# A change to a kernel

A Trainium2 kernel in Tile for eight cores. Each change is traced through the code before it is run; then its result is given, and at the end why.

## The inputs

From the reference program:

~~~python
kernel_name = 'mk_rec_standalone_d1_rec_c916c6'
_drawn_inputs = setup_float32
def setup_float32(seed: int = 0):
    np.random.seed(seed)
    _w = jnp.asarray
    def _rec_inputs():
        import jax
        import jax.numpy as jnp
        _rk = jax.random.key(0)
        r_embedded_features = -0.000611745 + 1.00059 * jax.random.normal(jax.random.fold_in(_rk, 1), (1024, 39, 16), jnp.float32)
        return r_embedded_features
    r_embedded_features = _rec_inputs()
    def _L0_rec_setup():
        import jax, jax.numpy as jnp
        import numpy as np
        B, F0, D = (4096, 39, 16)
        CIN = [128, 128, 128]
        def _cin_layer(X0, Xi, W, b):
            H = W.shape[0]
            F0_, Fi = (X0.shape[1], Xi.shape[1])
            Wr = W.reshape(H, F0_, Fi)
            return jnp.einsum('hjk,bjd,bkd->bhd', Wr, X0, Xi) + b[None, :, None]
        key = jax.random.key(0)
        ks = jax.random.split(key, 4)
        x = jax.random.normal(ks[0], (B, F0, D), dtype=jnp.float32)
        fields = [F0] + CIN
        inp = {'embedded_features': x}
        for i in range(len(CIN)):
            cin = F0 * fields[i]
            cout = fields[i + 1]
            kw = jax.random.fold_in(ks[1], i)
            inp[f'W{i}'] = jax.random.normal(kw, (cout, cin), dtype=jnp.float32) / np.sqrt(cin)
            inp[f'b{i}'] = jnp.zeros((cout,), dtype=jnp.float32)
        return inp
    _L0_rec_all = _L0_rec_setup()
    _L0_rec_in = {k: v for k, v in _L0_rec_all.items() if k in ('W0', 'b0', 'W1', 'b1', 'W2', 'b2', )}
    del _L0_rec_all
    return {
        "r_embedded_features": r_embedded_features,
        "L0_rec_W0": _L0_rec_in["W0"],
        "L0_rec_b0": _L0_rec_in["b0"],
        "L0_rec_W1": _L0_rec_in["W1"],
        "L0_rec_b1": _L0_rec_in["b1"],
        "L0_rec_W2": _L0_rec_in["W2"],
        "L0_rec_b2": _L0_rec_in["b2"],
    }
def setup_float32(seed=0):
    import zlib
    import numpy as np
    out = dict(_drawn_inputs(seed))
    spreads = {'L0_rec_b0': (0.0, 0.1), 'L0_rec_b1': (0.0, 0.1), 'L0_rec_b2': (0.0, 0.1)}
    factors = {}
    for name, (base, spread) in spreads.items():
        noise = np.random.default_rng([zlib.crc32(name.encode()), seed]).standard_normal(out[name].shape)
        drawn = base * np.exp(spread * noise) if base else spread * noise
        out[name] = jnp.asarray(drawn.astype(out[name].dtype))
    for name, factor in factors.items():
        out[name] = (out[name] * factor).astype(out[name].dtype)
    return out
def setup_inputs():
    return {k: jnp.asarray(v).astype(jnp.bfloat16) for k, v in setup_float32(0).items()}
~~~

## The kernel

This version passes the check below.

~~~python
import concourse.bass as bass
from concourse import mybir
from concourse.masks import make_identity
BF = mybir.dt.bfloat16
F32 = mybir.dt.float32
ACTF = mybir.ActivationFunctionType
MULT = mybir.AluOpType.mult
ADD = mybir.AluOpType.add
AXX = mybir.AxisListType.X
F = 39
D = 16
H = 128
P = 128
NB = [16, 32, 32, 32, 16]
NC = len(NB)
B0 = [sum(NB[:c]) for c in range(NC)]
BL = B0[-1]
XR = 59
def input_shard_spec():
    return {"r_embedded_features": (("core_a", "core_b", "hbm"), None, None)}
def view(ap, dims, off=0, parts=None, p0=0):
    p = ap.ap[0]
    return bass.AP(ap.tensor, ap.offset + p0 * p[0] + off, [[p[0], parts or p[1]]] + [list(x) for x in dims])
def kernel(tc, ins, outs):
    nc = tc.nc
    x0 = ins["r_embedded_features"]
    w0, w1, w2 = (ins["L0_rec_W%d" % i] for i in range(3))
    b0, b1, b2 = (ins["L0_rec_b%d" % i] for i in range(3))
    out = outs[0]
    with (
        tc.tile_pool(name="const", bufs=1) as cst,
        tc.tile_pool(name="zp", bufs=3) as zp,
        tc.tile_pool(name="bp", bufs=2) as bp,
        tc.tile_pool(name="ps", bufs=2, space=bass.MemoryType.PSUM) as ps,
        tc.tile_pool(name="ps1", bufs=1, space=bass.MemoryType.PSUM) as ps1,
        tc.tile_pool(name="dr", bufs=1, space=bass.MemoryType.DRAM) as dr,
    ):
        def ctile(shape, dt, name):
            return cst.tile(shape, dt, name=name)
        xn = ctile([P, XR, D], BF, "xn")
        wb = ctile([P, 58, F], BF, "wb")
        w1n = ctile([P, F * H], BF, "w1n")
        w2n = ctile([P, F * H], BF, "w2n")
        bb = ctile([P, 3], BF, "bb")
        b2r = ctile([1, H], BF, "b2r")
        w0v = w0[:, :].rearrange("h (j k) -> h j k", j=F)
        nc.sync.dma_start(out=xn[:, 0:F, :], in_=x0[:, :, :])
        nc.scalar.dma_start(out=xn[:, F:XR, :], in_=x0[:, 0:XR - F, :])
        nc.sync.dma_start(out=wb[:, 0:F, :], in_=w0v)
        nc.scalar.dma_start(out=wb[:, F:58, :], in_=w0v[:, 0:58 - F, :])
        ident = ctile([P, P], BF, "ident")
        make_identity(nc, ident[:])
        nc.sync.dma_start(out=w1n[:, 36 * H:39 * H], in_=w1[:, 36 * H:39 * H])
        nc.sync.dma_start(out=w1n[:, 0:12 * H], in_=w1[:, 0:12 * H])
        for i, b in enumerate((b0, b1, b2)):
            nc.gpsimd.dma_start(out=bb[:, i:i + 1], in_=b[:].unsqueeze(1))
        nc.gpsimd.dma_start(out=b2r[:], in_=b2[:].unsqueeze(0))
        sel = ctile([XR, 8, 3, F], BF, "sel")
        nc.vector.tensor_copy(out=sel[:, 7, :, :], in_=view(ident[:], [[0, 3], [1, F]], 0, parts=XR))
        nc.vector.tensor_copy(out=sel[:, 0:7, :, :], in_=view(ident[:], [[3, 7], [1, 3], [1, F]], 0, parts=XR))
        rsel = ctile([P, 4, 4, 32], BF, "rsel")
        for r in range(4):
            nc.vector.tensor_copy(out=rsel[:, r, :, :], in_=view(ident[:], [[0, 4], [4, 32]], r))
        ones = ctile([1, P], BF, "ones")
        nc.vector.memset(ones[:], 16.0)
        mask = ctile([P, 8], F32, "mask")
        nc.vector.tensor_reduce(out=mask[:], in_=ident[:].rearrange("p (b d) -> p b d", d=D), axis=AXX, op=ADD)
        xq = ctile([P, 16, 40], BF, "xq")
        nc.vector.memset(xq[:, :, 39:40], 1.0)
        xt = ctile([XR, 2048], BF, "xt")
        xs = dr.tile([XR, 2048], BF, name="xs")
        tps = []
        for half in range(2):
            tp = ps.tile([XR, 8, P], BF, name="tp", tag="t")
            for d in range(8):
                nc.tensor.transpose(tp[:, d, :], xn[:, :, half * 8 + d], ident[:])
            tps.append(tp)
        def xt_evac(eng, half, ba, bb_):
            dst = xt[:, ba * D:bb_ * D].rearrange("p (b d) -> p d b", d=D)[:, half * 8:half * 8 + 8, :]
            src = tps[half][:, :, ba:bb_]
            if eng == 0:
                nc.scalar.copy(out=dst, in_=src)
            else:
                nc.vector.tensor_copy(out=dst, in_=src)
        e0 = NB[0]
        xt_evac(0, 0, 0, e0)
        xt_evac(0, 1, 0, e0)
        nc.sync.dma_start(out=xs[:, 0:e0 * D], in_=xt[:, 0:e0 * D])
        wa = ctile([P, F, 58], BF, "wa")
        nc.vector.tensor_copy(out=wa[:, :, F:58], in_=wb[:, 0:F, 0:58 - F])
        nc.vector.tensor_copy(out=wa[:, 0:20, 0:F], in_=wb[:, 0:20, :])
        nc.scalar.copy(out=wa[:, 20:F, 0:F], in_=wb[:, 20:F, :])
        nc.vector.memset(view(wb[:], [[F + 1, F]]), 0.0)
        ws = ctile([P, 7, 3, F], BF, "ws")
        w0t = ctile([117, 7, H], BF, "w0t")
        def w0_add(a, b):
            ns = 3 if b < 7 else 2
            nc.vector.tensor_tensor(out=ws[:, a:b, 0:ns, :], in0=view(wa[:], [[3, b - a], [1, ns], [59, F]], 3 * a),
                                    in1=view(wb[:], [[3 * F, b - a], [F, ns], [F + 1, F]], 3 * F * a), op=ADD)
        def w0_tr(a, b):
            tpw = ps.tile([117, 4, H], BF, name="tpw", tag="t")
            m = 117 if b < 7 else 78
            for t in range(a, b):
                nc.tensor.transpose(tpw[0:m, t - a, :], view(ws[:], [[1, m]], t * 117), ident[:])
            nc.scalar.copy(out=w0t[0:m, a:b, :], in_=tpw[0:m, 0:b - a, :])
        ar = ctile([117, 2048], BF, "ar")
        xsv = xs[:, :]
        XW = xsv.ap[0][0]
        def xsrc(dims, off):
            return bass.AP(xsv.tensor, xsv.offset + off, [list(x) for x in dims])
        def load_bt(c):
            n, o = NB[c] * D, B0[c] * D
            bt = bp.tile([117, 7, n], BF, name="bt", tag="bt")
            for s in range(3):
                nt = 7 if s < 2 else 6
                nc.sync.dma_start(out=bt[s * F:(s + 1) * F, 0:nt, :], in_=xsrc([[XW, F], [3 * XW, nt], [1, n]], o + s * XW))
            return bt
        def load_xr_nat(c):
            n, o = NB[c] * D, B0[c] * D
            xr = bp.tile([P, 12, n], BF, name="xr", tag="xr")
            nc.sync.dma_start(out=xr[:, 9:12, :], in_=xsrc([[0, 128], [XW, 3], [1, n]], o + 36 * XW))
            return xr
        def load_xr(c, xr, ga, gb, eng=None):
            n, o = NB[c] * D, B0[c] * D
            for j in range(4):
                (eng or nc.sync).dma_start(out=xr[32 * j:32 * j + 32, ga:gb, :],
                                           in_=xsrc([[0, 32], [4 * XW, gb - ga], [1, n]], o + (4 * ga + j) * XW))
        x1 = ctile([P, 2048], BF, "x1")
        bf = ctile([P, 3], F32, "bf")
        def l1_mm(acc, z, m, a, b):
            for t in range(a, b):
                nc.tensor.matmul(acc[:], lhsT=w0t[0:m, t, :], rhs=z[0:m, t - a, :], start=(t == 0), stop=(t == 6))
        def l1_first():
            c, n, o = 0, NB[0] * D, 0
            acc = ps1.tile([P, n], F32, name="acc1", tag="acc1")
            sp = []
            ap_ = ps.tile([117, n], F32, name="selp", tag="g")
            nc.tensor.matmul(ap_[:], lhsT=view(sel[:], [[1, 117]], 7 * 117), rhs=xt[:, 0:n], start=True, stop=True)
            nc.scalar.copy(out=ar[:, 0:n], in_=ap_[:])
            for q in range(4):
                a, b = 2 * q, min(2 * q + 2, 7)
                m = 117 if b < 7 else 78
                bq = ps.tile([117, 2, n], F32, name="selp", tag=("acc2", "g")[q % 2])
                for t in range(a, b):
                    nc.tensor.matmul(bq[0:m, t - a, :], lhsT=view(sel[:], [[1, m]], t * 117), rhs=xt[:, 0:n],
                                     start=True, stop=True)
                z = zp.tile([117, 2, n], BF, name="z0", tag="z")
                nc.vector.tensor_tensor(out=z[0:m, 0:b - a, :], in0=bq[0:m, 0:b - a, :],
                                        in1=view(ar[:], [[0, b - a], [1, n]], 0, parts=m), op=MULT)
                sp.append((z, m, a, b))
                if q == 0:
                    w0_add(0, 4)
                    w0_add(4, 6)
                    w0_add(6, 7)
            w0_tr(0, 4)
            w0_tr(4, 6)
            w0_tr(6, 7)
            for z, m, a, b in sp:
                l1_mm(acc, z, m, a, b)
            nc.scalar.activation(out=x1[:, 0:n], in_=acc[:], func=ACTF.Identity, bias=bf[:, 0:1])
            xk = bp.tile([P, 4, n], BF, name="xk", tag="xk")
            for h in range(2):
                rp = ps.tile([P, 2, n], F32, name="rp", tag="g")
                for r in range(2):
                    nc.tensor.matmul(rp[:, r, :], lhsT=view(rsel[:], [[1, 128]], (2 * h + r) * 128), rhs=x1[:, 0:n],
                                     start=True, stop=True)
                nc.scalar.copy(out=xk[:, 2 * h:2 * h + 2, :], in_=rp[:])
            return xk
        def layer1(c, bt):
            n, o = NB[c] * D, B0[c] * D
            acc = ps1.tile([P, n], F32, name="acc1", tag="acc1")
            for a, b in ((0, 6), (6, 7)):
                m = 117 if b < 7 else 78
                z = zp.tile([P, b - a, n], BF, name="z", tag="z")
                nc.vector.tensor_tensor(out=z[0:m, :, :], in0=bt[0:m, a:b, :],
                                        in1=view(ar[:], [[0, b - a], [1, n]], o, parts=m), op=MULT)
                l1_mm(acc, z, m, a, b)
            nc.scalar.activation(out=x1[:, o:o + n], in_=acc[:], func=ACTF.Identity, bias=bf[:, 0:1])
            xd = dr.tile([P, n], BF, name="xd%d" % c)
            nc.sync.dma_start(out=xd[:, :], in_=x1[:, o:o + n])
            xk = bp.tile([P, 4, n], BF, name="xk", tag="xk")
            for j in range(4):
                nc.sync.dma_start(out=xk[32 * j:32 * j + 32, :, :], in_=xd[:, :].rearrange("(q r) n -> q r n", r=4))
            return xk
        w1t = ctile([P, F, H], BF, "w1t")
        w2t = ctile([P, F, H], BF, "w2t")
        def prep_w(dst, i0, srcs):
            for q in range(0, len(srcs), 8):
                n = min(8, len(srcs) - q)
                tpw = ps.tile([P, 8, H], BF, name="tpw2", tag="t")
                for i in range(n):
                    nc.tensor.transpose(tpw[:, i, :], srcs[q + i], ident[:])
                nc.scalar.copy(out=dst[:, i0 + q:i0 + q + n, :], in_=tpw[:, 0:n, :])
        def w1g(g):
            return [view(w1n[:], [[4, 128]], 4 * g * H + r) for r in range(4)]
        x2 = ctile([P, 2048], BF, "x2")
        x2t = ctile([P, 16, P], BF, "x2t")
        G = ctile([P, 40, P], BF, "G")
        def l2_nat(c, acc, xr):
            n, o = NB[c] * D, B0[c] * D
            z = zp.tile([P, 3, n], BF, name="z", tag="z")
            nc.vector.tensor_tensor(out=z[:], in0=xr[:, 9:12, :], in1=view(x1[:], [[0, 3], [1, n]], o), op=MULT)
            for i in range(3):
                nc.tensor.matmul(acc[:], lhsT=w1t[:, 36 + i, :], rhs=z[:, i, :], start=(i == 0), stop=False)
        def l2_unit(c, acc, xr, xk, r, ga, gb, last=False):
            n = NB[c] * D
            z = zp.tile([P, gb - ga, n], BF, name="z", tag="z")
            nc.vector.tensor_tensor(out=z[:], in0=xr[:, ga:gb, :], in1=view(xk[:], [[0, gb - ga], [1, n]], r * n), op=MULT)
            for g in range(ga, gb):
                nc.tensor.matmul(acc[:], lhsT=w1t[:, 4 * g + r, :], rhs=z[:, g - ga, :], start=False,
                                 stop=(last and g == gb - 1))
        def l2_end(c, acc):
            n, o = NB[c] * D, B0[c] * D
            nc.scalar.activation(out=x2[:, o:o + n], in_=acc[:], func=ACTF.Identity, bias=bf[:, 1:2])
        bd = ctile([P, 16, 8, 40], BF, "bd")
        def prep_bd():
            tpx = ps.tile([P, 16, 40], BF, name="tpx", tag="t")
            for t in range(16):
                nc.tensor.transpose(tpx[:, t, 0:F], xt[0:F, t * 128:(t + 1) * 128], ident[0:F, 0:F])
            nc.scalar.copy(out=xq[:, :, 0:F], in_=tpx[:, :, 0:F])
            for b in range(8):
                nc.scalar.activation(out=bd[:, :, b, :], in_=xq[:], func=ACTF.Copy, scale=mask[:, b:b + 1])
        def gram(c):
            nt, t0 = NB[c] // 8, B0[c] // 8
            tpx = ps.tile([P, nt, P], BF, name="tpg", tag="t")
            for i in range(nt):
                nc.tensor.transpose(tpx[:, i, :], x2[:, (t0 + i) * 128:(t0 + i + 1) * 128], ident[:])
            nc.scalar.copy(out=x2t[:, t0:t0 + nt, :], in_=tpx[:])
            for i in range(nt):
                t = t0 + i
                gp = ps.tile([P, 8, 40], F32, name="gp", tag="g")
                nc.tensor.matmul(gp[:], lhsT=x2t[:, t, :], rhs=bd[:, t, :, :], start=True, stop=True)
                dst = G[:, :, t * 8:t * 8 + 8].rearrange("p j b -> p b j")
                if c == NC - 1 and i % 2 == 1:
                    nc.vector.tensor_copy(out=dst, in_=gp[:])
                else:
                    nc.scalar.copy(out=dst, in_=gp[:])
        def gather(src, w, name):
            every = ctile([P, 8, w], BF, name)
            with tc.collective(replica_groups=[list(range(8))], shared_outs=[every[:]], sems=1) as cc:
                (recv,) = cc.sems
                inc = cc.remote_dma_broadcast_einops(every[:], src, remote_sem=recv, repeat="R p f -> S p R f")
                cc.wait_inc(recv, inc, acquire=[every[:]])
            return every
        outv = out[:, :].rearrange("(r b) h -> b r h", r=8)
        xr = {0: load_xr_nat(0)}
        load_xr(0, xr[0], 0, 3, nc.scalar)
        nc.vector.tensor_copy(out=bf[:], in_=bb[:])
        xk = {0: l1_first()}
        prep_w(w1t, 36, [view(w1n[:], [[1, 128]], j * H) for j in (36, 37, 38)])
        prep_w(w1t, 0, w1g(0) + w1g(1))
        prep_w(w1t, 8, w1g(2))
        nc.sync.dma_start(out=w1n[:, 12 * H:24 * H], in_=w1[:, 12 * H:24 * H])
        load_xr(0, xr[0], 3, 6)
        for half in range(2):
            xt_evac(half, half, e0, P)
        nc.sync.dma_start(out=xs[:, e0 * D:2048], in_=xt[:, e0 * D:2048])
        nc.sync.dma_start(out=w1n[:, 24 * H:36 * H], in_=w1[:, 24 * H:36 * H])
        load_xr(0, xr[0], 6, 9)
        acc = ps.tile([P, NB[0] * D], F32, name="acc2", tag="acc2")
        l2_nat(0, acc, xr[0])
        for r in range(4):
            l2_unit(0, acc, xr[0], xk[0], r, 0, 3)
        prep_w(w1t, 12, w1g(3) + w1g(4))
        prep_w(w1t, 20, w1g(5))
        for s in range(3):
            nc.sync.dma_start(out=ar[s * F:(s + 1) * F, e0 * D:2048], in_=xsrc([[XW, F], [1, 2048 - e0 * D]], e0 * D))
        bt = load_bt(1)
        for r in range(4):
            l2_unit(0, acc, xr[0], xk[0], r, 3, 6)
        prep_w(w1t, 24, w1g(6) + w1g(7))
        prep_w(w1t, 32, w1g(8))
        xr[1] = load_xr_nat(1)
        load_xr(1, xr[1], 0, 9)
        xk[1] = layer1(1, bt)
        for r in range(4):
            l2_unit(0, acc, xr[0], xk[0], r, 6, 9, r == 3)
        l2_end(0, acc)
        prep_bd()
        bt = load_bt(2)
        nc.sync.dma_start(out=w2n[:], in_=w2[:, :])
        w2s = [view(w2n[:], [[1, 128]], j * H) for j in range(F)]
        for c in range(1, NC):
            acc = ps.tile([P, NB[c] * D], F32, name="acc2", tag="acc2")
            l2_nat(c, acc, xr[c])
            l2_unit(c, acc, xr[c], xk[c], 0, 0, 9)
            gram(c - 1)
            if c + 1 < NC:
                xr[c + 1] = load_xr_nat(c + 1)
                load_xr(c + 1, xr[c + 1], 0, 9)
                xk[c + 1] = layer1(c + 1, bt)
                if c + 2 < NC:
                    bt = load_bt(c + 2)
            if c == NC - 1:
                rb = ctile([P, 2, H], BF, "rb")
                nc.vector.memset(rb[96:P, :, :], 0.0)
                r2p = ps1.tile([P, H], F32, name="r2p", tag="res")
                nc.tensor.matmul(r2p[0:BL, :], lhsT=ones[:, 0:BL], rhs=b2r[:], start=True, stop=False)
                for j in range(F):
                    nc.tensor.matmul(r2p[0:BL, :], lhsT=G[:, j, 0:BL], rhs=w2t[:, j, :], start=False, stop=(j == F - 1))
                nc.scalar.copy(out=rb[0:BL, 1, :], in_=r2p[0:BL, :])
                r1p = ps1.tile([P, H], F32, name="r1p", tag="res")
                nc.tensor.matmul(r1p[0:BL, :], lhsT=G[:, 39, 0:BL], rhs=ident[:], start=True, stop=True)
                nc.scalar.copy(out=rb[0:BL, 0, :], in_=r1p[0:BL, :])
                eb = gather(rb[:].rearrange("p l h -> p (l h)"), 2 * H, "eb")
                nc.sync.dma_start(out=outv[0:BL, :, H:3 * H], in_=eb[0:BL, :, :])
            l2_unit(c, acc, xr[c], xk[c], 1, 0, 9)
            if c == 1:
                prep_w(w2t, 0, w2s)
            l2_unit(c, acc, xr[c], xk[c], 2, 0, 9)
            if c == NC - 2:
                r0p = ps1.tile([P, H], F32, name="r0p", tag="res")
                for d in range(D):
                    nc.tensor.matmul(r0p[:], lhsT=view(x1[:], [[D, 128]], d), rhs=ident[:], start=(d == 0), stop=(d == D - 1))
                r0 = ctile([P, H], BF, "r0")
                nc.scalar.copy(out=r0[:], in_=r0p[:])
                ea = gather(r0[:], H, "ea")
                nc.sync.dma_start(out=outv[:, :, 0:H], in_=ea[:])
            if c < NC - 1:
                l2_unit(c, acc, xr[c], xk[c], 3, 0, 9, True)
            else:
                l2_unit(c, acc, xr[c], xk[c], 3, 0, 5)
                l2_unit(c, acc, xr[c], xk[c], 3, 5, 7)
                l2_unit(c, acc, xr[c], xk[c], 3, 7, 9, True)
            l2_end(c, acc)
        c = NC - 1
        gram(c)
        nb = NB[c]
        rc = ctile([P, 2, nb], BF, "rc")
        nc.vector.tensor_copy(out=rc[:, 0, :], in_=G[:, 39, BL:P])
        b2x = ctile([P, 1], F32, "b2x")
        nc.scalar.mul(out=b2x[:], in_=bf[:, 2:3], mul=16.0)
        rp = ps1.tile([P, nb], F32, name="rl", tag="res")
        for j in range(F):
            nc.tensor.matmul(rp[:], lhsT=w2t[:, j, :], rhs=G[:, j, BL:P], start=(j == 0), stop=(j == F - 1))
        nc.scalar.activation(out=rc[:, 1, :], in_=rp[:], func=ACTF.Identity, bias=b2x[:])
        ec = gather(rc[:].rearrange("p l b -> p (l b)"), 2 * nb, "ec")
        fin = ctile([8 * nb, 2, H], BF, "fin")
        fp = ps.tile([8 * nb, 2, H], BF, name="fp", tag="t")
        ecc = ctile([P, 2, 8, nb], BF, "ecc")
        nc.vector.tensor_copy(out=ecc[:], in_=ec[:].rearrange("p r (l b) -> p l r b", l=2))
        for l in range(2):
            nc.tensor.transpose(fp[:, l, :], ecc[:, l, :, :].rearrange("p r b -> p (r b)"), ident[:])
        nc.scalar.copy(out=fin[:], in_=fp[:])
        for r in range(8):
            (nc.sync if r % 2 else nc.scalar).dma_start(
                out=out[r * P + BL:(r + 1) * P, H:3 * H], in_=fin[r * nb:(r + 1) * nb, :, :].rearrange("b l h -> b (l h)"))
~~~

## The check

Each version is built for the chip and then run in the instruction-level simulator with its race detector on. The run must end, and the outputs must be finite and agree with the reference within bounds. A version can fail by a data race, a semaphore race, a deadlock, NaN or inf, wrong values, a read of memory that it has not written, or a refusal by the build. The simulator fills memory that was never written with NaN and refuses most reads of bytes that still belong to an earlier tile. Tile gives a tile its slot at its first write; tiles of one tag take their slots in the order in which the code first writes them, while other ready work may be reordered; a deadlock over slots is found when the kernel is built.

## Change 1, to the kernel above

~~~diff
--- before.py
+++ after.py
@@ -1,3 +1,4 @@
+from contextlib import ExitStack
 import concourse.bass as bass
 from concourse import mybir
 from concourse.masks import make_identity
@@ -6,6 +7,7 @@
 ACTF = mybir.ActivationFunctionType
 MULT = mybir.AluOpType.mult
 ADD = mybir.AluOpType.add
+ET = mybir.EngineType
 AXX = mybir.AxisListType.X
 F = 39
 D = 16
@@ -34,7 +36,9 @@
         tc.tile_pool(name="ps", bufs=2, space=bass.MemoryType.PSUM) as ps,
         tc.tile_pool(name="ps1", bufs=1, space=bass.MemoryType.PSUM) as ps1,
         tc.tile_pool(name="dr", bufs=1, space=bass.MemoryType.DRAM) as dr,
+        ExitStack() as ms,
     ):
+        ms.enter_context(tc.manual_schedule(engines={ET.PE, ET.DVE, ET.Activation, ET.SP}))
         def ctile(shape, dt, name):
             return cst.tile(shape, dt, name=name)
         xn = ctile([P, XR, D], BF, "xn")
@@ -44,29 +48,32 @@
         bb = ctile([P, 3], BF, "bb")
         b2r = ctile([1, H], BF, "b2r")
         w0v = w0[:, :].rearrange("h (j k) -> h j k", j=F)
+        def load_w1(a, b):
+            nc.sync.dma_start(out=w1n[:, a * H:b * H], in_=w1[:, a * H:b * H])
         nc.sync.dma_start(out=xn[:, 0:F, :], in_=x0[:, :, :])
         nc.scalar.dma_start(out=xn[:, F:XR, :], in_=x0[:, 0:XR - F, :])
         nc.sync.dma_start(out=wb[:, 0:F, :], in_=w0v)
         nc.scalar.dma_start(out=wb[:, F:58, :], in_=w0v[:, 0:58 - F, :])
         ident = ctile([P, P], BF, "ident")
         make_identity(nc, ident[:])
-        nc.sync.dma_start(out=w1n[:, 36 * H:39 * H], in_=w1[:, 36 * H:39 * H])
-        nc.sync.dma_start(out=w1n[:, 0:12 * H], in_=w1[:, 0:12 * H])
         for i, b in enumerate((b0, b1, b2)):
             nc.gpsimd.dma_start(out=bb[:, i:i + 1], in_=b[:].unsqueeze(1))
         nc.gpsimd.dma_start(out=b2r[:], in_=b2[:].unsqueeze(0))
+        load_w1(36, 39)
+        load_w1(0, 12)
+        load_w1(12, 24)
         sel = ctile([XR, 8, 3, F], BF, "sel")
         nc.vector.tensor_copy(out=sel[:, 7, :, :], in_=view(ident[:], [[0, 3], [1, F]], 0, parts=XR))
         nc.vector.tensor_copy(out=sel[:, 0:7, :, :], in_=view(ident[:], [[3, 7], [1, 3], [1, F]], 0, parts=XR))
         rsel = ctile([P, 4, 4, 32], BF, "rsel")
         for r in range(4):
             nc.vector.tensor_copy(out=rsel[:, r, :, :], in_=view(ident[:], [[0, 4], [4, 32]], r))
-        ones = ctile([1, P], BF, "ones")
-        nc.vector.memset(ones[:], 16.0)
         mask = ctile([P, 8], F32, "mask")
         nc.vector.tensor_reduce(out=mask[:], in_=ident[:].rearrange("p (b d) -> p b d", d=D), axis=AXX, op=ADD)
         xq = ctile([P, 16, 40], BF, "xq")
         nc.vector.memset(xq[:, :, 39:40], 1.0)
+        ones = ctile([1, P], BF, "ones")
+        nc.vector.memset(ones[:], 16.0)
         xt = ctile([XR, 2048], BF, "xt")
         xs = dr.tile([XR, 2048], BF, name="xs")
         tps = []
@@ -87,9 +94,8 @@
         xt_evac(0, 1, 0, e0)
         nc.sync.dma_start(out=xs[:, 0:e0 * D], in_=xt[:, 0:e0 * D])
         wa = ctile([P, F, 58], BF, "wa")
+        nc.vector.tensor_copy(out=wa[:, :, 0:F], in_=wb[:, 0:F, :])
         nc.vector.tensor_copy(out=wa[:, :, F:58], in_=wb[:, 0:F, 0:58 - F])
-        nc.vector.tensor_copy(out=wa[:, 0:20, 0:F], in_=wb[:, 0:20, :])
-        nc.scalar.copy(out=wa[:, 20:F, 0:F], in_=wb[:, 20:F, :])
         nc.vector.memset(view(wb[:], [[F + 1, F]]), 0.0)
         ws = ctile([P, 7, 3, F], BF, "ws")
         w0t = ctile([117, 7, H], BF, "w0t")
@@ -98,11 +104,18 @@
             nc.vector.tensor_tensor(out=ws[:, a:b, 0:ns, :], in0=view(wa[:], [[3, b - a], [1, ns], [59, F]], 3 * a),
                                     in1=view(wb[:], [[3 * F, b - a], [F, ns], [F + 1, F]], 3 * F * a), op=ADD)
         def w0_tr(a, b):
-            tpw = ps.tile([117, 4, H], BF, name="tpw", tag="t")
+            tpw = ps1.tile([117, 4, H], BF, name="tpw", tag="res")
             m = 117 if b < 7 else 78
             for t in range(a, b):
                 nc.tensor.transpose(tpw[0:m, t - a, :], view(ws[:], [[1, m]], t * 117), ident[:])
             nc.scalar.copy(out=w0t[0:m, a:b, :], in_=tpw[0:m, 0:b - a, :])
+        bf = ctile([P, 3], F32, "bf")
+        w0_add(0, 4)
+        w0_add(4, 6)
+        w0_add(6, 7)
+        nc.vector.tensor_copy(out=bf[:], in_=bb[:])
+        b2x = ctile([P, 1], F32, "b2x")
+        nc.vector.tensor_scalar_mul(out=b2x[:], in0=bf[:, 2:3], scalar1=16.0)
         ar = ctile([117, 2048], BF, "ar")
         xsv = xs[:, :]
         XW = xsv.ap[0][0]
@@ -125,8 +138,18 @@
             for j in range(4):
                 (eng or nc.sync).dma_start(out=xr[32 * j:32 * j + 32, ga:gb, :],
                                            in_=xsrc([[0, 32], [4 * XW, gb - ga], [1, n]], o + (4 * ga + j) * XW))
+        w1t = ctile([P, F, H], BF, "w1t")
+        w2t = ctile([P, F, H], BF, "w2t")
+        def prep_w(dst, i0, srcs):
+            for q in range(0, len(srcs), 8):
+                n = min(8, len(srcs) - q)
+                tpw = ps.tile([P, 8, H], BF, name="tpw2", tag="t")
+                for i in range(n):
+                    nc.tensor.transpose(tpw[:, i, :], srcs[q + i], ident[:])
+                nc.scalar.copy(out=dst[:, i0 + q:i0 + q + n, :], in_=tpw[:, 0:n, :])
+        def w1g(g):
+            return [view(w1n[:], [[4, 128]], 4 * g * H + r) for r in range(4)]
         x1 = ctile([P, 2048], BF, "x1")
-        bf = ctile([P, 3], F32, "bf")
         def l1_mm(acc, z, m, a, b):
             for t in range(a, b):
                 nc.tensor.matmul(acc[:], lhsT=w0t[0:m, t, :], rhs=z[0:m, t - a, :], start=(t == 0), stop=(t == 6))
@@ -144,17 +167,17 @@
                 for t in range(a, b):
                     nc.tensor.matmul(bq[0:m, t - a, :], lhsT=view(sel[:], [[1, m]], t * 117), rhs=xt[:, 0:n],
                                      start=True, stop=True)
-                z = zp.tile([117, 2, n], BF, name="z0", tag="z")
+                z = ctile([117, 2, n], BF, "z0%d" % q)
                 nc.vector.tensor_tensor(out=z[0:m, 0:b - a, :], in0=bq[0:m, 0:b - a, :],
                                         in1=view(ar[:], [[0, b - a], [1, n]], 0, parts=m), op=MULT)
                 sp.append((z, m, a, b))
-                if q == 0:
-                    w0_add(0, 4)
-                    w0_add(4, 6)
-                    w0_add(6, 7)
+            xt_evac(1, 0, e0, P)
             w0_tr(0, 4)
+            xt_evac(0, 1, e0, P)
+            prep_w(w1t, 36, [view(w1n[:], [[1, 128]], j * H) for j in (36, 37, 38)])
             w0_tr(4, 6)
             w0_tr(6, 7)
+            prep_w(w1t, 0, w1g(0) + w1g(1))
             for z, m, a, b in sp:
                 l1_mm(acc, z, m, a, b)
             nc.scalar.activation(out=x1[:, 0:n], in_=acc[:], func=ACTF.Identity, bias=bf[:, 0:1])
@@ -182,17 +205,6 @@
             for j in range(4):
                 nc.sync.dma_start(out=xk[32 * j:32 * j + 32, :, :], in_=xd[:, :].rearrange("(q r) n -> q r n", r=4))
             return xk
-        w1t = ctile([P, F, H], BF, "w1t")
-        w2t = ctile([P, F, H], BF, "w2t")
-        def prep_w(dst, i0, srcs):
-            for q in range(0, len(srcs), 8):
-                n = min(8, len(srcs) - q)
-                tpw = ps.tile([P, 8, H], BF, name="tpw2", tag="t")
-                for i in range(n):
-                    nc.tensor.transpose(tpw[:, i, :], srcs[q + i], ident[:])
-                nc.scalar.copy(out=dst[:, i0 + q:i0 + q + n, :], in_=tpw[:, 0:n, :])
-        def w1g(g):
-            return [view(w1n[:], [[4, 128]], 4 * g * H + r) for r in range(4)]
         x2 = ctile([P, 2048], BF, "x2")
         x2t = ctile([P, 16, P], BF, "x2t")
         G = ctile([P, 40, P], BF, "G")
@@ -213,19 +225,22 @@
             n, o = NB[c] * D, B0[c] * D
             nc.scalar.activation(out=x2[:, o:o + n], in_=acc[:], func=ACTF.Identity, bias=bf[:, 1:2])
         bd = ctile([P, 16, 8, 40], BF, "bd")
-        def prep_bd():
+        def prep_bd_x():
             tpx = ps.tile([P, 16, 40], BF, name="tpx", tag="t")
             for t in range(16):
                 nc.tensor.transpose(tpx[:, t, 0:F], xt[0:F, t * 128:(t + 1) * 128], ident[0:F, 0:F])
             nc.scalar.copy(out=xq[:, :, 0:F], in_=tpx[:, :, 0:F])
-            for b in range(8):
+        def prep_bd(a, b_):
+            for b in range(a, b_):
                 nc.scalar.activation(out=bd[:, :, b, :], in_=xq[:], func=ACTF.Copy, scale=mask[:, b:b + 1])
-        def gram(c):
+        def gram_t(c):
             nt, t0 = NB[c] // 8, B0[c] // 8
             tpx = ps.tile([P, nt, P], BF, name="tpg", tag="t")
             for i in range(nt):
                 nc.tensor.transpose(tpx[:, i, :], x2[:, (t0 + i) * 128:(t0 + i + 1) * 128], ident[:])
             nc.scalar.copy(out=x2t[:, t0:t0 + nt, :], in_=tpx[:])
+        def gram_g(c):
+            nt, t0 = NB[c] // 8, B0[c] // 8
             for i in range(nt):
                 t = t0 + i
                 gp = ps.tile([P, 8, 40], F32, name="gp", tag="g")
@@ -244,18 +259,12 @@
             return every
         outv = out[:, :].rearrange("(r b) h -> b r h", r=8)
         xr = {0: load_xr_nat(0)}
-        load_xr(0, xr[0], 0, 3, nc.scalar)
-        nc.vector.tensor_copy(out=bf[:], in_=bb[:])
+        load_xr(0, xr[0], 0, 3)
         xk = {0: l1_first()}
-        prep_w(w1t, 36, [view(w1n[:], [[1, 128]], j * H) for j in (36, 37, 38)])
-        prep_w(w1t, 0, w1g(0) + w1g(1))
         prep_w(w1t, 8, w1g(2))
-        nc.sync.dma_start(out=w1n[:, 12 * H:24 * H], in_=w1[:, 12 * H:24 * H])
+        load_w1(24, 36)
         load_xr(0, xr[0], 3, 6)
-        for half in range(2):
-            xt_evac(half, half, e0, P)
         nc.sync.dma_start(out=xs[:, e0 * D:2048], in_=xt[:, e0 * D:2048])
-        nc.sync.dma_start(out=w1n[:, 24 * H:36 * H], in_=w1[:, 24 * H:36 * H])
         load_xr(0, xr[0], 6, 9)
         acc = ps.tile([P, NB[0] * D], F32, name="acc2", tag="acc2")
         l2_nat(0, acc, xr[0])
@@ -266,31 +275,40 @@
         for s in range(3):
             nc.sync.dma_start(out=ar[s * F:(s + 1) * F, e0 * D:2048], in_=xsrc([[XW, F], [1, 2048 - e0 * D]], e0 * D))
         bt = load_bt(1)
+        xr[1] = load_xr_nat(1)
+        load_xr(1, xr[1], 0, 9)
         for r in range(4):
             l2_unit(0, acc, xr[0], xk[0], r, 3, 6)
         prep_w(w1t, 24, w1g(6) + w1g(7))
         prep_w(w1t, 32, w1g(8))
-        xr[1] = load_xr_nat(1)
-        load_xr(1, xr[1], 0, 9)
         xk[1] = layer1(1, bt)
         for r in range(4):
             l2_unit(0, acc, xr[0], xk[0], r, 6, 9, r == 3)
         l2_end(0, acc)
-        prep_bd()
+        prep_bd_x()
+        prep_bd(0, 8)
         bt = load_bt(2)
-        nc.sync.dma_start(out=w2n[:], in_=w2[:, :])
         w2s = [view(w2n[:], [[1, 128]], j * H) for j in range(F)]
         for c in range(1, NC):
             acc = ps.tile([P, NB[c] * D], F32, name="acc2", tag="acc2")
             l2_nat(c, acc, xr[c])
-            l2_unit(c, acc, xr[c], xk[c], 0, 0, 9)
-            gram(c - 1)
+            gram_t(c - 1)
             if c + 1 < NC:
                 xr[c + 1] = load_xr_nat(c + 1)
                 load_xr(c + 1, xr[c + 1], 0, 9)
+            l2_unit(c, acc, xr[c], xk[c], 0, 0, 9)
+            if c + 1 < NC:
                 xk[c + 1] = layer1(c + 1, bt)
                 if c + 2 < NC:
                     bt = load_bt(c + 2)
+            gram_g(c - 1)
+            if c == 1:
+                nc.sync.dma_start(out=w2n[:], in_=w2[:, :])
+            l2_unit(c, acc, xr[c], xk[c], 1, 0, 9)
+            if c == 2:
+                prep_w(w2t, 0, w2s[0:24])
+            if c == 3:
+                prep_w(w2t, 24, w2s[24:39])
             if c == NC - 1:
                 rb = ctile([P, 2, H], BF, "rb")
                 nc.vector.memset(rb[96:P, :, :], 0.0)
@@ -303,10 +321,6 @@
                 nc.tensor.matmul(r1p[0:BL, :], lhsT=G[:, 39, 0:BL], rhs=ident[:], start=True, stop=True)
                 nc.scalar.copy(out=rb[0:BL, 0, :], in_=r1p[0:BL, :])
                 eb = gather(rb[:].rearrange("p l h -> p (l h)"), 2 * H, "eb")
-                nc.sync.dma_start(out=outv[0:BL, :, H:3 * H], in_=eb[0:BL, :, :])
-            l2_unit(c, acc, xr[c], xk[c], 1, 0, 9)
-            if c == 1:
-                prep_w(w2t, 0, w2s)
             l2_unit(c, acc, xr[c], xk[c], 2, 0, 9)
             if c == NC - 2:
                 r0p = ps1.tile([P, H], F32, name="r0p", tag="res")
@@ -323,13 +337,13 @@
                 l2_unit(c, acc, xr[c], xk[c], 3, 5, 7)
                 l2_unit(c, acc, xr[c], xk[c], 3, 7, 9, True)
             l2_end(c, acc)
+        nc.sync.dma_start(out=outv[0:BL, :, H:3 * H], in_=eb[0:BL, :, :])
         c = NC - 1
-        gram(c)
+        gram_t(c)
+        gram_g(c)
         nb = NB[c]
         rc = ctile([P, 2, nb], BF, "rc")
         nc.vector.tensor_copy(out=rc[:, 0, :], in_=G[:, 39, BL:P])
-        b2x = ctile([P, 1], F32, "b2x")
-        nc.scalar.mul(out=b2x[:], in_=bf[:, 2:3], mul=16.0)
         rp = ps1.tile([P, nb], F32, name="rl", tag="res")
         for j in range(F):
             nc.tensor.matmul(rp[:], lhsT=w2t[:, j, :], rhs=G[:, j, BL:P], start=(j == 0), stop=(j == F - 1))
~~~

### Trace

1. The hunks, in order.
 - An `ExitStack` enters `tc.manual_schedule(engines={ET.PE, ET.DVE, ET.Activation, ET.SP})` after the pools.
 - `load_w1` replaces the w1 DMAs: 36..39, 0..12 and 12..24 early, 24..36 later. `ones` moves below `xq`.
 - `wa[:, :, 0:F]` is written by one DVE copy.
 - `w0_tr` moves from tag `t` to `ps1` tag `res`. `w0_add`, `bf` and `b2x` move earlier, and `b2x` goes to DVE.
 - `w1t`, `w2t`, `prep_w` and `w1g` are defined earlier.
 - `z0` becomes four const tiles. The late `xt_evac` calls and two `prep_w` calls enter `l1_first`.
 - `prep_bd` and `gram` are split. `xr[1]`, the next `xr`, `layer1` and `w2n` move.
 - `w2t` is prepared as 24 blocks at c=2 and 15 at c=3. The `eb` store moves after the loop.

2. Does the fixed order make a deadlock over slots? With four engines in code order, a tile's first write waits for every access of the tile that held its slot. A cycle needs an access of the older tile that the code writes after the new tile's first write. Each tag is followed below.

3. Tag `t`, two slots. `tps[0]` and `tps[1]` take both. Their last reads are `xt_evac(1, 0, e0, P)` and `xt_evac(0, 1, e0, P)`. `w0_tr(0, 4)` stands between them, but it now takes `res`. The first later `t` tile is `prep_w(w1t, 36, ...)`, after both reads; `prep_w(w1t, 0, ...)` takes the other slot. Every later `t` tile (`tpw2`, `tpx`, `tpg`, `fp`) is written and evacuated inside its own call. No forward wait exists.

4. Tag `res`, one slot. `w0_tr` runs three times, each ending with its ACT copy before the next transpose. Then come `r0p` at c=3, `r2p` and `r1p` at c=4, and `rl`, each with its evacuation written before the next tile. PSUM: `t`, `g`, `acc2` at two banks each, and `acc1`, `res` at one, is eight banks. `tpw` is 4*128*2 = 1024 bytes, within a bank.

5. Tags `g` and `acc2`. `ap_` takes g0, q=0 acc2, q=1 g1, q=2 acc2, q=3 g0. The q=3 matmuls need the copy into `ar`, written before q=0. `rp` h=0 takes g1 after the q=1 multiply, h=1 takes g0 after the q=3 one. The c=0 `acc` takes the slot of q=0, already multiplied; c=1 takes that of q=2. For c=2, the slot holds c=0, closed by `l2_end(0, acc)`. Closed.

6. Tag `z`, three slots. Four `z0` tiles would all have stayed live until the `l1_mm` loop, with the fourth multiply waiting for matmuls written behind it. `z = ctile([117, 2, n], BF, "z0%d" % q)` gives four names instead, so that cycle is absent. Other `z` tiles are written and consumed at once. `acc1` has one slot; `l1_first` ends it at its activation before `layer1(1)`.

7. Pool `bp`. `xr`: c=0 and c=1 fill both slots; `load_xr_nat(2)` at c=1 waits for c=0's last `l2_unit(0, ..., 6, 9)`, written before the loop. `load_xr_nat(4)` at c=3 waits for c=2's readers, complete in iteration 2. `xk[c+1]` replaces `xk[c-1]`, equally past. `bt`: loads 1, 2, 3, 4; `load_bt(3)` follows `layer1(1)`, and `load_bt(4)` at c=2 follows `layer1(2)`. c=3 loads none and reads 4.

8. Can an engine's queue head wait for something behind it elsewhere? The data inputs, taken by writer: `xt` 0:256 is written, then `xs`, then `load_xr(0, ..., 0, 3)`, now on SP behind that write. `load_xr(1, ...)` and `load_bt(1)` follow the `xs[:, e0 * D:2048]` store, which follows both late evacuations in `l1_first`. The Trainium skill's page on DMA says two DMAs through one engine are not ordered and that a reader must wait for the full completion count; does the raw `bass.AP` of `xsrc` lose that wait? It carries `xsv.tensor`, the same DRAM tile, so the dependency tracking still has the overlap; the manual order fixes order on an engine and does not remove those waits.

9. `w1n`: blocks 0..12 feed `w1g(0..2)`, 12..24 feed `w1g(3..5)`, 24..36 feed `w1g(6..8)`, and `load_w1(24, 36)` stands before those. Blocks 36..39 are loaded first. The pieces do not overlap.

10. `w2n` is loaded at c=1 and first read at c=2 by `prep_w(w2t, 0, w2s[0:24])`, blocks 0..23. c=3 writes 24..38 as eight and seven. `r2p` at c=4 reads 0..38. All 39 are written.

11. W0 path: `wa` 0:F and F:58 are copied from `wb`, then the diagonal of `wb` is zeroed, then `w0_add` reads both. Moving the old ACT copy of rows 20..38 to DVE keeps the values and leaves it before the memset. In `ws`, t=6 has two groups, and `w0_tr(6, 7)` uses 78 columns; rows above 77 of t=6 are never read because `m = 78`.

12. `b2x` on DVE is `bf[:, 2:3]` times 16.0 into F32 in SBUF. `bf` is copied from `bb` one line before. An immediate scalar is legal for this engine. The value equals the former one.

13. Gram: `gram_t(c-1)` needs `x2`, set by `l2_end` of the previous c. `gram_g(c-1)` needs `x2t` and `bd`; `prep_bd(0, 8)` precedes the loop, after `prep_bd_x` fills `xq` and with column 39 set by memset. At c=4, `gram_g(3)` completes G columns 0..111 before `r2p` reads `0:BL`, BL = 112. `gram_t(4)` and `gram_g(4)` fill 112..127 before `rc`.

14. Gathers: does the moved `eb` store read early, or block SP? `eb` is a private const tile acquired by `wait_inc`, and the store is a tracked read after it. The `ea` store at c=3 can hold SP, but c=4 issues no loads, and every core has the same order. Stores to columns `H:3 * H` of `out` cover rows 0..111 and 112..127 of each shard separately. The internals of `tc.collective` and `manual_schedule` are not printed.

15. Space: const tiles come to about 109 KB, `zp` 27648 bytes, `bp` 47104 bytes, and `z0` adds 4 * 1024 = 4096 bytes. About 188 KB stands against the 208 KiB the Trainium skill's page on SBUF gives as usable.

16. Weighing: no forward slot wait, missing writer or changed value was found. The riskiest new access is the first `t` tile of `prep_w` behind the held `tps`; `xt_evac(0, 1, e0, P)` one line above closes it. The forecast is a pass, with residual doubt over how fixed order combines with the collectives.

Verdict before the run: it passes the check (chance of passing: 80 in 100).

### Result

The version passed the check.

## Why change 1 passed

A near version deadlocked:

~~~text
concourse.bass_interp.DeadlockException: Deadlock detected!
Tile tpw2_228 (needed by I-229, InstMatmult from kernel.py::148) is waiting for a slot of tag 't' of pool 'ps' (bufs=2); all of that tag's slots are held by tp_151, tp_160.
Tile z0_220 (needed by I-221, InstTensorTensor from kernel.py::171) is waiting for a slot of tag 'z' of pool 'zp' (bufs=3); all of that tag's slots are held by z0_206, z0_211, z0_216.
If the tiles on a line above must be live at the same time, raise bufs= for their tag or give some of them another tag.
Core 0, ins I-230, InstMatmult from kernel.py::148 deadlocked waiting for instruction I-229, InstMatmult from kernel.py::148 to start in instruction I-230
[cut]
~~~

From that version to this one:

~~~diff
--- before.py
+++ after.py
@@ -168,9 +168,11 @@
                     nc.tensor.matmul(bq[0:m, t - a, :], lhsT=view(sel[:], [[1, m]], t * 117), rhs=xt[:, 0:n],
                                      start=True, stop=True)
-                z = zp.tile([117, 2, n], BF, name="z0", tag="z")
+                z = ctile([117, 2, n], BF, "z0%d" % q)
                 nc.vector.tensor_tensor(out=z[0:m, 0:b - a, :], in0=bq[0:m, 0:b - a, :],
                                         in1=view(ar[:], [[0, b - a], [1, n]], 0, parts=m), op=MULT)
                 sp.append((z, m, a, b))
+            xt_evac(1, 0, e0, P)
             w0_tr(0, 4)
+            xt_evac(0, 1, e0, P)
             prep_w(w1t, 36, [view(w1n[:], [[1, 128]], j * H) for j in (36, 37, 38)])
             w0_tr(4, 6)
@@ -263,6 +265,4 @@
         load_w1(24, 36)
         load_xr(0, xr[0], 3, 6)
-        xt_evac(1, 0, e0, P)
-        xt_evac(0, 1, e0, P)
         nc.sync.dma_start(out=xs[:, e0 * D:2048], in_=xt[:, e0 * D:2048])
         load_xr(0, xr[0], 6, 9)
~~~

With `manual_schedule`, PE, DVE, ACT and SP keep code order, so a slot wait can close a cycle if the releasing access stands behind a blocked instruction. The weakest place is `l1_first`, where both `t` slots hold `tps` while the first `prep_w` needs one. Two edits keep it right: `xt_evac(1, 0, e0, P)` and `xt_evac(0, 1, e0, P)` stand before `prep_w(w1t, 36, ...)`, and `z = ctile([117, 2, n], BF, "z0%d" % q)` gives each of the four products its own tile.

The near version undid both. Its message names tpw2_228 waiting on slots held by tp_151 and tp_160, and z0_220 waiting on z0_206, z0_211 and z0_216. The printed order supplies the links. Releasing tp_151 needed `xt_evac(1, 0, ...)` on DVE, behind the multiply of z0_220. That multiply needed `l1_mm` to release a z tile, on PE behind I-229. Releasing tp_160 needed `xt_evac(0, 1, ...)` on ACT, behind the `prep_w` copy. Either edit alone was not run.

The original kernel also had the late evacuations and four `z0` tiles on three slots. There ready work could be reordered, so the evacuations could go first. The rule comes from the stated check and the message.

On a chip. No chip run of this version is shown, and a pass in the simulator leaves that open.

The trace in hindsight. The forecast was right. Step 3 decided it for tag `t`, and step 6 for tag `z`; these are the two tags in the near version's message. Step 3 says "inside its own call" of every later `t` tile, but `fp` is written and copied at top level, with no forward wait. Step 6 calls the `z` wait alone "that cycle"; the message shows it together with the `t` wait, and the `z` wait alone was not run. The recounted space and slot figures hold. Step 14 left the internals of `tc.collective` and `manual_schedule` open; the pass settles that doubt for the simulator only.

To carry over. When a change fixes the order of several engines, list for each tag the accesses that release its held slots, and check that none stands, on its own engine, behind an instruction that directly or through another engine waits for that slot.
